# A change to a kernel

A Trainium2 kernel in raw Bass. Each change is traced through the code before it is run; then its result is given, and at the end why.

## The inputs

The reference program's inputs, by name, type and shape:

~~~text
x: float32 [16, 256, 512]
cond_2048: float32 [16, 512]
L0_cond_Wq: float32 [256, 256]
L0_cond_Wo: float32 [256, 256]
L2_cond_W_ih: float32 [512, 1536]
L2_cond_W_hh: float32 [512, 1536]
L2_cond_b_ih: float32 [1536]
L2_cond_b_hh: float32 [1536]
L3_cond_Wq: float32 [256, 256]
L3_cond_Wk: float32 [256, 256]
L3_cond_Wv: float32 [256, 256]
L3_cond_b: float32 [1]
~~~

## The kernel

This version passes the check below. Parts that the changes do not touch are left out, as marked.

~~~python
from contextlib import ExitStack
import math
import concourse.bass as bass
from concourse import mybir
F32 = mybir.dt.float32
BF16 = mybir.dt.bfloat16
F16 = mybir.dt.float16
ACT = mybir.ActivationFunctionType
ALU = mybir.AluOpType
AX_X = mybir.AxisListType.X
P = 128
B, C, T = 16, 256, 512
CC, TC = C // P, T // P
TAPS = 16
PAD = TAPS - 1
GATES = 3
# ... lines 17 to 19 left out
QW = 32
GH = 4
LAST = B - 1
# ... lines 23 to 26 left out
def wait(eng, sem, value):
    if not (isinstance(value, int) and value <= 0):
        eng.wait_ge(sem, value)
# ... lines 30 to 32 left out
class Counts:
    def __init__(self, eng, s, pairs):
        self.s, self.made = s, None
        if not isinstance(s, int):
# ... lines 37 to 39 left out
def active(s, off):
    return not isinstance(s, int) or 0 <= s + off <= LAST
# ... lines 42 to 44 left out
class Ring:
    def __init__(self, tasks, taken, banks, place=None):
        self.tasks, self.taken, self.banks = tasks, taken, banks
# ... lines 48 to 54 left out
    def free(self, eng, s, n):
        m = n
        while True:
# ... lines 58 to 60 left out
            if isinstance(s, int) and s < -2:
# ... lines 62 to 87 left out
def setup_part(nc, g):
    with ExitStack() as ctx:
        sb = lambda name, shape, dt: ctx.enter_context(nc.sbuf_tensor(name, shape, dt))
        sem = lambda name: ctx.enter_context(nc.semaphore(name))
# ... lines 92 to 131 left out
        @block.tensor
        def _(pe):
            pe.wait_ge(ident_ready, 1)
            pe.wait_ge(loaded, 16)
            for k in range(TC):
                last = pe.transpose(g.bank[0][:, k * TAPS:(k + 1) * TAPS], cond_sb[:, k * P:(k + 1) * P],
                                    g.ident[0:B, 0:B])
            last.then_inc(condT_ready, 1)
        @block.vector
        def _(dve):
            dve.wait_ge(loaded, 16)
            count = [0]
            def link(ins):
                count[0] += 1
                ins.then_inc(chain, 1)
                dve.wait_ge(chain, count[0])
            link(dve.tensor_scalar(inv_sb[:, :], cond_sb[:, :], -1.0, 1.0, ALU.mult, ALU.add))
            link(dve.tensor_scalar(rows_sb[:, :], inv_sb[:, :], NEG * math.sqrt(D0), None, ALU.mult))
            dve.wait_ge(condT_ready, 1)
            dve.tensor_copy(g.condT[:, :, :].rearrange("p k b -> p (k b)"), g.bank[0][:, 0:TC * TAPS])\
               .then_inc(rows_ready, 1)
            dve.wait_ge(bias_loaded, 32)
            dve.tensor_tensor(bias_sum[:, :], bias_f[0][:, :], bias_f[1][:, :], ALU.add).then_inc(bias_ready, 1)
# ... lines 155 to 162 stand in the diff
        sb = lambda name, shape, dt: ctx.enter_context(nc.sbuf_tensor(name, shape, dt))
        sem = lambda name: ctx.enter_context(nc.semaphore("l0_" + name))
        probs = sb("l0_probs", [P, 8, 2, T], F32)
        spare = Arena(g.region[:, 4 * TC * TC * GATES * P:])
        xin = spare.take([P, CC, T], F32)
        xres = sb("l0_xres", [P, CC, T], F32)
        mask_bc = Arena(g.region[:, REGION - 2 * T:]).take([P, T], F32)
        qu = spare.take([P, T], F32)
        kq = sb("l0_kq", [P, 2, CC, T], F32)
        v_sb = sb("l0_v", [P, 2, TC, C], F32)
        wq = sb("l0_wq", [P, CC, C], F32)
        wo = sb("l0_wo", [P, CC, C], F32)
        maxes = sb("l0_maxes", [P, 2, TC, GH], F32)
        rest = sb("l0_max_rest", [P, TC, GH], F32)
        spread = sb("l0_max_spread", [P, 2, TC, GH, QW], BF16)
        max_rows = sb("l0_max_rows", [P, 2, T], BF16)
        key_rows = sb("l0_key_rows", [P, 2, T], BF16)
        ctx_sb = sb("l0_ctx", [P, 2, CC, T], F32)
        den_sb = sb("l0_den", [P, T], F32)
        den_c = sb("l0_den_c", [P, H0 * T // P], F32)
        rden_bc = sb("l0_rden", [P, T], F32)
        ones = sb("l0_ones", [P, QW], F32)
        ident_b = sb("l0_ident", [P, P], BF16)
        tiny = sb("l0_tiny", [P, 1], F32)
        w_raw = xres
        pairs, o_ps, d_ps = g.exp_ps + [g.bank45], g.bank[6], g.bank[7]
# ... lines 189 to 195 left out
        kinds = ("st", "max", "q0", "q1", "v0", "v1", "mta", "mtb", "out")
        ready = {k: sem(k + "_ready") for k in kinds}
        taken = {k: sem(k + "_taken") for k in kinds}
        kq_done = [sem("kq0_done"), sem("kq1_done")]
        o_done, d_done, added = sem("o_done"), sem("d_done"), sem("added")
        split_chain, split_done, masks_set = sem("split_chain"), sem("split_done"), [sem("masks_lo_set"), sem("masks_hi_set")]
        o_taken, d_taken = sem("o_taken"), sem("d_taken")
# ... lines 203 to 205 left out
        for slot in range(SLOTS):
            order += [(slot, "st", slot, 0, 16), (slot, "max", slot, 1, 16)]
            for kind, off in (("mtb", 0), ("q1", 1), ("v1", 1), ("mta", 1), ("q0", 2), ("v0", 2), ("out", -1)):
                if AT[kind] == slot:
# ... lines 210 to 216 left out
        def _(sp):
# ... lines 218 to 221 left out
            def load_keys(b, par):
                sp.dma_start(key_rows[3:P:QW, par, :], g.rows[0, bass.ds(b, 1), :].broadcast_to([GH, T])).then_inc(keys_loaded, 16)
            def store_den(grp, count):
                wait(sp, d_taken, count)
                sp.dma_start(g.den_dram[GH * grp:GH * grp + GH, :], den_sb[0:P:QW, :]).then_inc(den_stored, 16)
            def load_rden(grp, count):
                wait(sp, ctx_ready, count)
                for j in range(GH):
                    sp.dma_start(rden_bc[QW * j:QW * j + QW, :],
                                 g.rden_dram[GH * grp + j:GH * grp + j + 1, :].broadcast_to([QW, T]))\
# ... lines 232 to 240 left out
            def step(s, par):
                if isinstance(s, int) and s > LAST:
# ... lines 243 to 246 left out
                if active(s, -1):
                    store_den(1, n(2, 0))
                    wait(sp, den_stored, n(32, 0))
                    sp.dma_start(den_c[:, :], g.den_dram[0:H0, :].rearrange("h (a n) -> (h a) n", n=H0 * T // P))\
                      .then_inc(den_read, 16)
                    wait(sp, recip_done, n(1, 0))
                    wait(sp, rden_loaded, n(128, -128))
                    sp.dma_start(g.rden_dram[0:H0, :].rearrange("h (a n) -> (h a) n", n=H0 * T // P), den_c[:, :])\
                      .then_inc(rden_stored, 16)
                    wait(sp, rden_stored, n(16, 0))
                    load_rden(0, n(2, -2))
                    wait(sp, ready["out"], n(1, -1))
                    if isinstance(s, int) and s == 1:
                        sp.wait_ge(w_turned, 2)
                    sp.dma_start(xres[:, :, :], g.x[bass.ds(s - 1, 1)].rearrange("o (c p) t -> p (o c) t", c=CC))\
                      .then_inc(xres_loaded, 16)
                if active(s, 1):
                    wait(sp, ready["st"], n(16, 0))
                if active(s, 2) and not (isinstance(s, int) and s == -2):
                    wait(sp, ready["q1"], n(1, 2))
                    load_x(s + 2)
                    wait(sp, kq_done[1], n(1, 2))
                    load_mask(s + 2)
                if active(s, 1) and not (isinstance(s, int) and s == -1):
                    load_keys(s + 1, 1 - par)
                if active(s, -1):
                    load_rden(1, n(2, -1))
# ... lines 274 to 279 stand in the diff
            def set_masks(half, kind, b):
                count = b
                if not isinstance(b, int):
                    count = pool.snap(pool.to_reg(b))
                wait(pool, ready[kind], count)
                if not isinstance(b, int):
                    b = pool.snap(pool.to_reg(count + 0))
# ... lines 287 to 305 stand in the diff
        def _(act):
            def evac_max(half, kind, b):
                wait(act, ready[kind], b + 1)
                wait(act, ready["st"], 16 * b - 8 * (1 - half))
                act.activation(max_rows[:, half, :], tasks.bank_of(kind)[:, 0, :].bitcast(BF16)[:, 0:T], ACT.Copy)\
                   .then_inc(taken[kind], 1)
            def evac_q(idx, kind, b):
                wait(act, ready[kind], b + 1)
                wait(act, kq_done[1 - idx], b + idx)
                wait(act, ready["v1" if idx == 0 else "v0"], b + idx)
                act.activation(qu[:, :], tasks.bank_of(kind)[:, 0, :], ACT.Copy).then_inc(taken[kind], 1)
            def evac_v(idx, kind, b, par):
                wait(act, ready[kind], b + 1)
                wait(act, o_done, SEGS * (b - 2) + 4 * (idx + 1))
                act.activation(v_sb[:, par, :, idx * P:idx * P + P],
                               tasks.bank_of(kind)[:, 0, :].rearrange("p (k o) -> p k o", k=TC), ACT.Copy)\
                   .then_inc(taken[kind], 1)
            def load_gru_weights(n):
                if n < 2 * TC * GATES:
                    which, k, slot = n // (TC * GATES), n // GATES % TC, n % GATES
                    w, dram, gate = gru_weights(g)[which], (g.l2_wi, g.l2_wh)[which], (0, 2, 1)[slot]
                    act.dma_start(w[:, k, slot, :], dram[k * P:k * P + P, gate * T:gate * T + T]).then_inc(g.gru_w_loaded, 16)
            def load_gru_biases(j):
                act.wait_ge(kq_done[1], B)
                for slot in range(4):
                    rows = bass.AP(tensor=g.bias_dram.tensor, offset=g.bias_dram.offset + slot * T + j * QW,
                                   ap=[[0, QW], [P, TC], [1, QW]])
                    act.dma_start(g.gru_bias[QW * j:QW * j + QW, slot, :].rearrange("p (c f) -> p c f", c=TC), rows)\
                       .then_inc(g.gru_bias_loaded, 16)
            def evac_sums(s, par, grp):
                wait(act, o_done, SEGS * s + 4 * (grp + 1))
# ... lines 337 to 350 stand in the diff
                    if isinstance(s, int) and s in (0, 1):
                        load_gru_weights(SLOTS * s + slot)
                    if isinstance(s, int) and s == LAST and slot in (3, 5, 7, 11):
# ... lines 354 to 360 stand in the diff
                    if slot == AT["q1"] and active(s, 1):
                        evac_q(1, "q1", s + 1)
                    if slot == AT["v1"] and active(s, 1):
                        evac_v(1, "v1", s + 1, 1 - par)
                    if slot == AT["mta"] and active(s, 1):
# ... lines 366 to 372 stand in the diff
                    if slot == AT["v0"] and active(s, 2):
                        evac_v(0, "v0", s + 2, par)
                    if slot == AT["out"] and active(s, -1):
                        wait(act, ready["out"], s)
                        act.activation(g.x1[:, :, bass.ds(s - 1, 1), PAD:],
                                       tasks.bank_of("out")[:, :, :].rearrange("p i (k o c) -> p (i k) o c", k=2, o=1), ACT.Copy)\
                           .then_inc(taken["out"], 1)
            pipeline(act, step, LAST + 1)
            act.wait_ge(ones_ready, 1)
            act.activation(tiny[:, :], ones[:, 0:1], ACT.Sigmoid)
        @block.vector
        def _(dve):
            dve.memset(key_rows[:, :, :], -1.0).then_inc(rows_set, 1)
            dve.memset(spread[:, :, :, :, :], 0.0).then_inc(spread_set, 1)
            dve.memset(ones[:, :], 1.0).then_inc(ones_ready, 1)
            dve.tensor_copy(ident_b[:, :], g.ident[:, :]).then_inc(ident_set, 1)
            dve.wait_ge(w_turned, 1)
            dve.tensor_copy(wq[:, :, :].rearrange("p c o -> p (c o)"), g.bank[0][:, :]).then_inc(w_taken, 1)
            dve.wait_ge(w_turned, 2)
            dve.tensor_copy(wo[:, :, :].rearrange("p c o -> p (c o)"), g.bank[1][:, :]).then_inc(w_taken, 1)
            def split(half, kind, b):
                n = 2 * b + half
                m = maxes[:, half, :, :]
                part = lambda i: spread[:, half, :, :, i]
# ... lines 397 to 400 left out
                dve.tensor_tensor(rest[:, :, :], m, part(0), ALU.subtract).then_inc(split_chain, 1)
                wait(dve, split_chain, 4 * n + 2)
                dve.tensor_copy(part(1), rest[:, :, :]).then_inc(split_chain, 1)
                wait(dve, split_chain, 4 * n + 3)
                dve.tensor_tensor(rest[:, :, :], rest[:, :, :], part(1), ALU.subtract).then_inc(split_chain, 1)
                wait(dve, split_chain, 4 * n + 4)
                dve.tensor_copy(part(2), rest[:, :, :]).then_inc(split_done, 1)
            first = first_chunk(g)
            CONV = TAPS * TC
            def conv_tap(bs, m, before):
                k, tt = m // TC, m % TC
                tap = (k - 1) % TAPS
                acc = first[:, tt, bs, :]
                more = acc
                if k == 0:
                    more = g.x1[:, tt, bs, PAD:PAD + CW]
                else:
                    wait(dve, conv_done, before + m - TC + 1)
                dve.scalar_tensor_tensor(out=acc, in0=g.x1[:, tt, bs, tap:tap + CW], scalar=g.condT[:, tt, tap:tap + 1], in1=more,
                                         op0=ALU.mult, op1=ALU.add).then_inc(conv_done, 1)
            def conv_early(slot):
                if slot == 0:
                    dve.wait_ge(taken["out"], B - 2)
# ... lines 424 to 430 stand in the diff
            def scale_last(grp):
                dve.wait_ge(d_taken, 2 * LAST + grp + 1)
                dve.wait_ge(o_taken, 2 * LAST + grp + 1)
                dve.tensor_tensor(ctx_sb[:, LAST % 2, grp, :], ctx_sb[:, LAST % 2, grp, :], den_sb[:, :], ALU.mult).then_inc(ctx_ready, 1)
            def step(s, par):
                for slot in range(SLOTS):
                    if active(s, 1):
                        half, qt, hp = max_tile(slot)
                        wait(dve, ready["max"], 16 * (s + 1) + slot + 1)
                        if slot % 8 == 0:
                            wait(dve, split_done, 2 * s + half + 1)
                        dve.tensor_reduce(maxes[:, half, qt, 2 * hp:2 * hp + 2], tasks.bank_of("max", slot)[:, :, :], AX_X, ALU.max)\
                           .then_inc(taken["max"], 1)
                        if slot % 8 == 7:
                            split(half, "mtb" if half else "mta", s + 1)
                    for kind, idx, off in (("q1", 1, 1), ("q0", 0, 2)):
                        if slot == AT[kind] and active(s, off):
                            b = s + off
                            wait(dve, taken[kind], b + 1)
                            wait(dve, mask_loaded, 16 * (b + 1))
                            wait(dve, ready["st"], 16 * (b - 2) + 8 * (idx + 1))
                            dve.tensor_tensor(kq[:, par if idx == 0 else 1 - par, idx, :], qu[:, :], mask_bc[:, :], ALU.mult)\
                               .then_inc(kq_done[idx], 1)
                    if isinstance(s, int) and (s, slot) in ((LAST, 10), (LAST + 1, 2)):
                        invert_last(s - LAST)
                    if isinstance(s, int) and (s, slot) in ((LAST, 13), (LAST + 1, 2)):
                        scale_last(s - LAST)
                    if isinstance(s, int) and s > LAST:
                        conv_early(SLOTS * (s - LAST) + slot)
                        continue
                    if slot == AT["reciprocal"] and active(s, -1):
                        wait(dve, den_read, 16 * s)
                        dve.reciprocal(den_c[:, :], den_c[:, :]).then_inc(recip_done, 1)
                    if slot in SCALE and active(s, -1):
                        grp = SCALE.index(slot)
                        wait(dve, rden_loaded, 16 * GH * (2 * (s - 1) + grp + 1))
                        wait(dve, o_taken, 2 * (s - 1) + grp + 1)
                        dve.tensor_tensor(ctx_sb[:, 1 - par, grp, :], ctx_sb[:, 1 - par, grp, :], rden_bc[:, :], ALU.mult)\
                           .then_inc(ctx_ready, 1)
                    if isinstance(s, int) and s >= LAST:
                        conv_early(SLOTS * (s - LAST) + slot)
            pipeline(dve, step, LAST + 1)
            dve.wait_ge(taken["out"], B)
            for m in range(CONV):
                conv_tap(slice(B - 2, B), m, CONV)
        @block.tensor
        def _(pe):
            keep_busy(pe, g, o_ps, 12)
            pe.wait_ge(w_loaded, 32)
            for n in range(2):
                for m in range(CC):
                    for c in range(CC):
# ... lines 483 to 489 left out
            def products(s, par, slot):
                seg, hp = slot // 2, slot % 2
                grp, kt = seg // 4, seg % 4
                half, qt, mp = max_tile(slot)
                at = {kind: next(n for n, t in enumerate(tasks.tasks) if t[1] == kind and t[2] == slot) for kind in ("st", "max")}
                if active(s, 0):
                    if slot % 8 == 0:
                        wait(pe, taken["mtb" if grp else "mta"], s + 1)
                        wait(pe, keys_loaded, 16 * (s + 1))
                    tasks.free(pe, s, at["st"])
                    for i in range(2):
                        row = QW * (2 * hp + i)
                        pe.matmul(tasks.bank(at["st"])[:, i, :], key_rows[row:row + NPART, par, kt * P:kt * P + P],
                                  max_rows[row:row + NPART, grp, :], start=True, stop=False)
                if active(s, 1):
                    if slot % 8 == 0:
                        wait(pe, kq_done[half], s + 2)
                    tasks.free(pe, s, at["max"])
                    for i in range(2):
                        rows = slice(QW * (2 * mp + i), QW * (2 * mp + i) + QW)
                        last = pe.matmul(tasks.bank(at["max"])[:, i, :], kq[rows, 1 - par, half, qt * P:qt * P + P],
                                         kq[rows, 1 - par, half, :], start=True, stop=True)
                    last.then_inc(ready["max"], 1)
                if active(s, 0):
                    for i in range(2):
                        rows = slice(QW * (2 * hp + i), QW * (2 * hp + i) + QW)
                        last = pe.matmul(tasks.bank(at["st"])[:, i, :], kq[rows, par, grp, kt * P:kt * P + P], kq[rows, par, grp, :],
                                         start=False, stop=True)
                    last.then_inc(ready["st"], 1)
            def weighted_sums(s, par, seg):
                grp, kt = seg // 4, seg % 4
                wait(pe, taken["st"], 16 * s + 2 * seg + 2)
                if kt == 0:
                    wait(pe, taken["v1" if grp else "v0"], s + 1)
                    wait(pe, o_taken, 2 * s + grp)
                for j in range(GH):
                    h = GH * grp + j
# ... lines 527 to 547 stand in the diff
                if kind in ("q0", "q1"):
                    idx, b = (0, s + 2) if kind == "q0" else (1, s + 1)
                    wait(pe, x_loaded, 16 * (b + 1))
                    for c in range(CC):
                        last = pe.matmul(out[:, 0, :], wq[:, c, idx * P:idx * P + P], xin[:, c, :],
                                         start=(c == 0), stop=(c == CC - 1))
                if kind in ("v0", "v1"):
                    q, b = ("q0", s + 2) if kind == "v0" else ("q1", s + 1)
                    wait(pe, taken[q], b + 1)
                    for kt in range(TC):
                        last = pe.transpose(out[:, 0, kt * P:kt * P + P], qu[:, kt * P:kt * P + P], g.ident[:, :])
                if kind in ("mta", "mtb"):
                    half, b = (0, s + 1) if kind == "mta" else (1, s)
                    wait(pe, split_done, 2 * b + half + 1)
                    wait(pe, masks_set[half], b + 1)
                    turned = out[:, 0, :].bitcast(BF16)
                    for qt in range(TC):
                        last = pe.transpose(turned[:, qt * P:qt * P + P], spread[:, half, qt, :, :].rearrange("p h c -> p (h c)"),
                                            ident_b[:, :])
                if kind == "out":
                    wait(pe, ctx_ready, 2 * s)
                    wait(pe, xres_loaded, 16 * s)
                    for k in range(TC):
                        ts = slice(k * P, k * P + P)
                        o = out[:, k // 2, k % 2 * C:k % 2 * C + C]
                        for c in range(CC):
                            pe.matmul(o, ctx_sb[:, 1 - par, c, ts], wo[:, c, :], start=(c == 0), stop=(c == CC - 1))
                        for c in range(CC):
                            last = pe.matmul(out[:, k // 2, k % 2 * C + c * P:k % 2 * C + c * P + P], xres[:, c, ts], g.ident[:, :],
                                             is_transpose=True, start=False, stop=True, skip_group_check=True)
                last.then_inc(ready[kind], 1)
            def step(s, par):
                for slot in range(SLOTS):
                    products(s, par, slot)
                    if isinstance(s, int) and s == -1:
                        keep_busy(pe, g, o_ps, 2)
                    if isinstance(s, int) and s > LAST and slot == AT["out"]:
                        pe.wait_ge(o_taken, 2 * B)
                        keep_busy(pe, g, o_ps, 20)
                    for n, (_, kind, idx, off, per) in tasks.at(slot):
                        if kind not in ("st", "max") and active(s, off):
                            tasks.free(pe, s, n)
                            task(s, par, n, kind)
                    seg = slot // 2 - 1
                    if slot % 2 == 0 and seg >= 0 and active(s, 0):
# ... lines 593 to 602 stand in the diff
            for par in range(2):
                for first, slots in ((0, slice(0, 1)), (2, slice(1, 3)), (4, slice(3, 4))):
                    pe.matmul(g.bank[first + par][:, 0:(slots.stop - slots.start) * P], g.ident[:, :],
                              g.gru_bias[:, slots, :].rearrange("p a n -> p (a n)"), start=True, stop=True, skip_group_check=True)
def gru_part(nc, g):
    G2 = 2 * P
    HALF = B
    SWAP = [(i + HALF) % QW for i in range(QW)]
    with ExitStack() as ctx:
        sb = lambda name, shape, dt: ctx.enter_context(nc.sbuf_tensor(name, shape, dt))
        sem = lambda name: ctx.enter_context(nc.semaphore("gru_" + name))
        wi, wh = gru_weights(g)
        x_st = sb("gru_x_st", [P, 2, TC, 2, B], F32)
        hT = sb("gru_hT", [P, 2, TC, QW + HALF], F32)
        h_swap = sb("gru_h_swap", [P, P], F32)
        bias = g.gru_bias
        r_sb, z_sb, n_sb = sb("gru_r", [P, P], F32), sb("gru_z", [P, P], F32), sb("gru_n", [P, P], F32)
        m_sb, d_sb, e_sb, h_sb = (sb("gru_" + k, [P, P], F32) for k in ("m", "d", "e", "h"))
        r_ps, n_ps, z_ps = [g.bank[0], g.bank[1]], [g.bank[2], g.bank[3]], [g.bank[4], g.bank[5]]
        a_ps = g.bank[7]
        biased, h_set, h0_loaded, hT0_ready = sem("biased"), sem("h_set"), sem("h0_loaded"), sem("hT0_ready")
        x_ready, x_used = sem("x_ready"), sem("x_used")
        r_in, n_in, z_in = sem("r_ready"), sem("n_ready"), sem("z_ready")
        r_done, z_done, n_done = sem("r_done"), sem("z_done"), sem("n_done")
        m_done, a_done, d_done, e_done, h_done = (sem(k + "_done") for k in ("m", "a", "d", "e", "h"))
        copied = sem("copied")
        swap_done, hT_ready, added = sem("swap_done"), sem("hT_ready"), sem("added")
# ... lines 630 to 636 left out
        def _(sp):
            sp.wait_ge(h_set, 1)
            for j in range(TC):
                sp.dma_start(h_swap[QW * j:QW * j + HALF, :].rearrange("p (c f) -> p c f", c=TC), group_of(g.cond, j)).then_inc(h0_loaded, 16)
# ... lines 641 to 643 left out
        def _(pool):
# ... lines 645 to 648 left out
            def add(t, p):
                q = 1 - p
                if isinstance(t, int):
# ... lines 652 to 656 left out
                pool.tensor_tensor(dst, dst, hT[:, q, :, HALF:QW], ALU.add).then_inc(added, 1)
            def pair_steps(pair, par, more=True, last=False):
# ... lines 659 to 662 left out
                for p in range(2):
                    add(2 * pair + p, p)
# ... lines 665 to 672 left out
            pool.tensor_copy(hT[:, 0, :, HALF:QW], g.condT[:, :, :]).then_inc(hT0_ready, 1)
# ... lines 674 to 686 left out
        def _(pe):
            pe.wait_ge(g.gru_w_loaded, 16 * 2 * TC * GATES)
            def feed(pair, par, gate, ks):
                out = (r_ps[par], n_ps[par], z_ps[par])[gate]
                if 0 in ks:
                    if gate == 0:
                        wait(pe, x_ready, pair + 1)
                    if not (isinstance(pair, int) and pair < 2):
                        wait(pe, biased, GATES * (pair - 2) + gate + 1)
                for k in ks:
                    for j in range(TC):
                        last = pe.matmul(out[QW * j:QW * j + QW, 0:P], x_st[:, par, k, :, :],
# ... lines 699 to 701 left out
            def recur(t, p, par):
                rows = HALF if p == 0 else QW
                state = slice(QW - rows, QW)
                gates = ((r_ps[par], slice(0, P), 0, r_in), (n_ps[par], slice(P, 2 * P), 1, n_in), (z_ps[par], slice(0, P), 2, z_in))
                def products(which, ks):
                    out, cols, gate, done = which
                    for k in ks:
                        for j in range(TC):
                            last = pe.matmul(out[QW * j:QW * j + rows, cols], hT[:, p, k, state],
# ... lines 711 to 730 left out
        def _(act):
# ... lines 732 to 740 left out
            def step(pair, par, more=None):
# ... lines 742 to 754 left out
                if not (isinstance(pair, int) and pair + 2 >= N // 2):
# ... lines 756 to 767 left out
        def _(dve):
            dve.memset(h_swap[:, :], 0.0).then_inc(h_set, 1)
            def conv_tap(n, m):
# ... lines 771 to 777 left out
                dve.scalar_tensor_tensor(out=acc, in0=src, scalar=g.condT[:, tt, tap:tap + 1], in1=acc,
                                         op0=ALU.mult, op1=ALU.add).then_inc(conv_done, 1)
            def greatest(n, tt):
                if n == CHUNKS - 1:
                    wait(dve, conv_done, CONV * n)
                else:
                    wait(dve, added, CW * (n + 1))
# ... lines 785 to 787 left out
            def step(pair, par, taps, after=()):
                gates = n_ps[par]
                for p in range(2):
# ... lines 791 to 796 left out
                    dve.tensor_tensor(a_ps[:, 0:P], gates[:, 0:P], m_sb[:, :], ALU.add).then_inc(a_done, 1)
                    if not (isinstance(t, int) and t == 0):
# ... lines 799 to 801 left out
                    dve.tensor_tensor(d_sb[:, :], h_swap[:, :], n_sb[:, :], ALU.subtract).then_inc(d_done, 1)
                    wait(dve, d_done, t + 1)
# ... lines 804 to 806 left out
                    for half in range(2):
                        cols = slice(2 * QW * half, 2 * QW * half + 2 * QW)
                        dve.tensor_tensor(h_sb[:, cols], n_sb[:, cols], e_sb[:, cols], ALU.add).then_inc(h_done, 1)
                        if half == 0:
                            wait(dve, added, t - 1)
                        wait(dve, h_done, 2 * t + half + 1)
                        dve.transpose(hT[:, 1 - p, 2 * half:2 * half + 2, (1 - p) * HALF:(1 - p) * HALF + QW],
                                      h_sb[:, cols].rearrange("p (c f) -> p c f", f=QW)).then_inc(hT_ready, 1)
# ... lines 815 to 826 left out
            dve.tensor_scalar(tap1[:, :, :], g.condT[:, :, TAPS - 1:TAPS], 1.0, None, ALU.add).then_inc(copied, 1)
# ... lines 828 to 833 left out
def l3_part(nc, g):
# ... lines 835 to 839 left out
    SEGS = 16
    GROUPS, HH = H3 // GH, H3 // 2
    LOADS = 6
    AT = {("xn", 0): ((2, 2),), ("mtb", 0): ((4, 0),), ("xn", 1): ((6, 2),), ("q", 0): ((8, 2), (10, 2)), ("q", 1): ((12, 2), (14, 2)),
          ("k", 0): ((16, 2), (18, 2)), ("mta", 0): ((20, 1),), ("k", 1): ((22, 2), (24, 2)), ("v", 0): ((26, 1), (28, 1)),
# ... lines 845 to 852 left out
    with ExitStack() as ctx:
        sb = lambda name, shape, dt: ctx.enter_context(nc.sbuf_tensor(name, shape, dt))
        sem = lambda name: ctx.enter_context(nc.semaphore("l3_" + name))
        stack = g.region[:, 0:REGION // 2].bitcast(F16).rearrange("p (a w h t) -> p a w h t", a=2, w=2, h=HH)
        arena, spare = Arena(g.early), Arena(g.region[:, REGION // 2:4 * TC * TC * GATES * P])
        probs = spare.take([P, 4, 2, T], F32)
# ... lines 859 to 861 left out
        first = Arena(g.region[:, 4 * TC * TC * GATES * P + 2 * 3 * CC * C:])
        kq = [where.take([P, CC, T], F32) for where in (first, arena)]
        parts = [where.take([P, 2, CC, T], F16) for where in (first, arena)]
# ... lines 865 to 896 left out
        kinds = ("max", "xn", "q", "k", "v", "mta", "mtb")
        ready = {k: sem(k + "_ready") for k in kinds}
        taken = {k: sem(k + "_taken") for k in kinds}
# ... lines 900 to 912 left out
        PER = {"xn": 2, "q": 2, "k": 2, "v": 2, "mta": 1, "mtb": 1}
        def tile_at(slot):
            return (slot - FIRST) % SLOTS, 0 if slot < FIRST else 1
        def parts_at(slot):
            return [(kind, idx, part, part == len(AT[kind, idx]) - 1, off) for kind, idx in AT
                    for part, (at, off) in enumerate(AT[kind, idx]) if at == slot]
        order = [entry for slot in range(SLOTS) for entry in ((slot, "st", slot, 0, SLOTS), (slot, "max", *tile_at(slot), SLOTS))]
        taken["st"] = exp_done
        ring = Ring(order, taken, pairs, [n % 3 for n in range(2 * SLOTS - 1)] + [1])
        first_parts = sorted((AT[kind, idx][0], kind, idx) for kind, idx in AT)
# ... lines 923 to 925 left out
        def _(sp):
            def load_stack(s, par, half, before):
                hs = slice(HH // 2 * half, HH // 2 * half + HH // 2)
                wait(sp, stack_loaded[half], before)
# ... lines 930 to 946 left out
            def store_den(par, grp, count):
                wait(sp, o_taken, count)
                sp.dma_start(g.den_dram[GH * grp:GH * grp + GH, :], o_sb[D3:P:QW, par, grp, :]).then_inc(den_stored, 16)
# ... lines 950 to 955 left out
            def load_rden(grp, count):
                wait(sp, scaled, count)
                for j in range(GH):
                    h = GH * grp + j
                    sp.dma_start(rden_bc[QW * j:QW * j + D3, grp % 2, :], g.rden_dram[h:h + 1, :].broadcast_to([D3, T]))\
                      .then_inc(rden_loaded[grp % 2], 16)
            def load_x3(s, grp, stored, count):
                wait(sp, x3_stored, stored)
                wait(sp, out_stored[grp % 2], count)
                for j in range(GH):
                    h = GH * grp + j
                    sp.dma_start(out_sb[QW * j:QW * j + D3, grp % 2, :],
                                 g.x3_dram[bass.ds(s, 1), h * D3:h * D3 + D3, :].rearrange("o r n -> (o r) n"))\
                      .then_inc(x3_loaded[grp % 2], 16)
            def store_out(s, grp, count):
                wait(sp, scaled, count)
                for j in range(GH):
                    h = GH * grp + j
                    sp.dma_start(g.out[bass.ds(s, 1), h * D3:h * D3 + D3, :].rearrange("o r n -> (o r) n"),
                                 out_sb[QW * j:QW * j + D3, grp % 2, :]).then_inc(out_stored[grp % 2], 16)
            def load_last_x3(grp):
                for j in range(GH):
                    h = GH * grp + j
                    sp.dma_start(out_last[grp][QW * j:QW * j + D3, :],
                                 g.x3_dram[LAST:LAST + 1, h * D3:h * D3 + D3, :].rearrange("o r n -> (o r) n"))\
                      .then_inc(last_x3, 16)
            def store_last(grp):
                sp.wait_ge(last_scaled, grp + 1)
                for j in range(GH):
                    h = GH * grp + j
                    sp.dma_start(g.out[LAST:LAST + 1, h * D3:h * D3 + D3, :].rearrange("o r n -> (o r) n"),
                                 out_last[grp][QW * j:QW * j + D3, :]).then_inc(last_stored, 16)
# ... lines 988 to 1022 left out
            def step(s, par):
                if isinstance(s, int) and s >= LAST:
# ... lines 1025 to 1101 left out
            for done in out_stored:
                sp.wait_ge(done, 16 * GH * 2 * LAST)
            sp.wait_ge(last_stored, 16 * H3)
        @block.gpsimd
        def _(pool):
# ... lines 1107 to 1114 left out
            def split_max(n, kind, need):
                wait(pool, taken[kind], need)
                wait(pool, mrow_stored, 16 * n)
                pool.tensor_tensor(max_parts[:, 0, :], neg_max[:, :], zeros[:, :], ALU.add).then_inc(mp_chain, 1)
# ... lines 1119 to 1124 left out
            def finish(s, par, grp):
                wait(pool, rden_loaded[grp % 2], 16 * GH * (2 * s + grp // 2 + 1))
# ... lines 1127 to 1129 left out
                wait(pool, x3_loaded[grp % 2], 16 * GH * (2 * s + grp // 2 + 1))
                pool.tensor_tensor(out_sb[:, grp % 2, :], out_sb[:, grp % 2, :], o_sb[:, par, grp, :], ALU.add).then_inc(scaled, 1)
# ... lines 1132 to 1134 left out
            def step(s, par):
                if isinstance(s, int) and s > LAST:
                    return
                if active(s, 0):
                    split_max(2 * s + 1, "mtb", s + 1)
# ... lines 1140 to 1146 left out
                if active(s, 1):
                    split_max(2 * (s + 1), "mta", s + 2)
# ... lines 1149 to 1154 left out
        def _(act):
# ... lines 1156 to 1159 left out
            def evac_sums(s, par, grp):
                wait(act, pv_done, SEGS * s + 4 * (grp + 1))
# ... lines 1162 to 1165 left out
            def evac(s, par, kind, idx):
# ... lines 1167 to 1175 left out
                if kind == "v":
                    b, to = (s + 1, 1 - par) if idx == 0 else (s, par)
                    wait(act, ready["v"], 2 * b + idx + 1)
                    wait(act, pv_done, SEGS * (b - 1))
                    act.activation(v_sb[:, to, 2 * idx:2 * idx + 2, :, 0:D3].rearrange("p k h d -> p (k h) d"),
                                   task_ps[:, :].rearrange("p (n d) -> p n d", d=D3), ACT.Copy).then_inc(taken["v"], 1)
                if kind == "mta":
                    evac_max(2 * (s + 1), "mta", s + 2)
                if kind == "mtb":
                    evac_max(2 * s + 1, "mtb", s + 1)
            def step(s, par):
                for slot in range(SLOTS):
                    seg, hp = slot // 2, slot % 2
                    if active(s, 0):
                        wait(act, st_ready, SLOTS * s + slot + 1)
                        wait(act, pv_done, SEGS * s + seg - 1)
                        act.activation(probs[:, 2 * (seg % 2) + hp, :, :], pairs[ring.place[2 * slot]][:, :, :], ACT.Exp, scale=factors[:, 2:3])\
# ... lines 1193 to 1211 left out
        def _(dve):
            dve.memset(o_ps[:, :], 0.0).then_inc(o_const, 1)
            dve.tensor_copy(sel.rearrange("p (j f) -> p j f", j=GH), g.ident[:, D3:P:QW].rearrange("p (j o) -> p j o", o=1).broadcast_to([P, GH, QW]))\
# ... lines 1215 to 1222 left out
            def finish_last(grp):
                dve.wait_ge(den_spread, grp + 1)
                wait(dve, last_chain, 2 * grp)
                dve.reciprocal(rden_last, task_ps[:, :]).then_inc(last_chain, 1)
# ... lines 1227 to 1230 left out
                dve.tensor_tensor(out_last[grp], out_last[grp], o_sb[:, LAST % 2, grp, :], ALU.add).then_inc(last_scaled, 1)
            def step(s, par):
                for slot in range(SLOTS):
# ... lines 1234 to 1236 left out
                    for idx in range(CC):
                        if AT["k", idx][-1][0] == slot and active(s, 2):
# ... lines 1239 to 1243 left out
                    if isinstance(s, int) and (s, slot) in LAST_OUT:
                        finish_last(LAST_OUT.index((s, slot)))
                    if slot == RECIPROCAL and active(s, -1) and not (isinstance(s, int) and s > LAST):
                        wait(dve, den_read, 16 * s)
                        dve.reciprocal(den_c[:, :], den_c[:, :]).then_inc(recip_done, 1)
                    tile, off = tile_at(slot)
                    if active(s, off):
                        head, qt = 2 * (tile // TC), tile % TC
                        half = head // HH
                        if tile % 16 == 0:
                            wait(dve, ready["mta" if half == 0 else "mtb"], s + off)
# ... lines 1255 to 1261 left out
            for w in range(2):
                dve.tensor_reduce(cols[:, 1 + 2 * w:3 + 2 * w], w_raw[:, w, :, :], AX_X, ALU.add, apply_absolute_value=True)\
# ... lines 1264 to 1275 left out
            link(dve.scalar_tensor_tensor(out=bound[:, 6:7], in0=bound[:, 0:1], scalar=1.0, in1=bound[:, 5:6], op0=ALU.add, op1=ALU.mult))
            link(dve.scalar_tensor_tensor(out=bound[:, 7:8], in0=b_sb[0:1, 0:1], scalar=-1.0, in1=b_sb[0:1, 0:1], op0=ALU.mult, op1=ALU.max))
            link(dve.scalar_tensor_tensor(out=bound[:, 6:7], in0=bound[:, 7:8], scalar=1.0, in1=bound[:, 6:7], op0=ALU.max, op1=ALU.max))
            link(dve.reciprocal(bound[:, 7:8], bound[:, 6:7]))
# ... lines 1280 to 1288 left out
            link(dve.tensor_scalar(rows_sb[:, 0, :], cond_sb[:, :], LOW, -LOW, ALU.mult, ALU.add))
# ... lines 1290 to 1296 left out
        def _(pe):
# ... lines 1298 to 1318 left out
            def scores(s, par, slot):
                seg, hp = slot // 2, slot % 2
                grp, kt = seg // 4, seg % 4
# ... lines 1322 to 1325 left out
                for hf in range(2):
                    rows = slice(HALF * hf, HALF * hf + KALL)
                    last = pe.matmul(pairs[ring.place[2 * slot]][:, hf, :], stack[rows, par, 0, 2 * grp + hp, kt * P:kt * P + P],
                                     stack[rows, par, 1, 2 * grp + hp, :], start=True, stop=True)
                last.then_inc(st_ready, 1)
            def weighted_sums(s, par, seg):
                grp, kt = seg // 4, seg % 4
                wait(pe, exp_done, SLOTS * s + 2 * seg + 2)
                if seg == 0:
# ... lines 1335 to 1337 left out
                for j in range(GH):
                    last = pe.matmul(o_ps[QW * j:QW * j + VW, :], v_sb[:, par, kt, GH * grp + j, :],
                                     probs[:, 2 * (seg % 2) + j // 2, j % 2, :], start=(kt == 0), stop=(kt == TC - 1))
                last.then_inc(pv_done, 1)
            def maxima(s, par, slot):
# ... lines 1343 to 1345 left out
                if isinstance(s, int) and s == -1 and tile == 0:
# ... lines 1347 to 1355 left out
            def task(s, par, kind, idx, part, done, off):
# ... lines 1357 to 1374 left out
                if kind in ("mta", "mtb"):
                    half, b = (0, s + 1) if kind == "mta" else (1, s)
# ... lines 1377 to 1381 left out
            def spread_den(grp):
                if grp == 0:
                    pe.wait_ge(o_const, 2)
                    pe.wait_ge(taken["mtb"], B)
# ... lines 1386 to 1389 left out
            def step(s, par):
                for slot in range(SLOTS):
# ... lines 1392 to 1398 left out
                    if slot % 2:
                        seg = slot // 2 - 1
                        if seg >= 0 and active(s, 0):
                            weighted_sums(s, par, seg)
                        if seg < 0 and active(s, -1):
                            weighted_sums(s - 1, 1 - par, SEGS - 1)
                    if isinstance(s, int) and (s, slot) in LAST_OUT:
                        spread_den(LAST_OUT.index((s, slot)))
            pipeline(pe, step, LAST + 1)
def build(nc, x, cond, l0_wq, l0_wo, l2_wi, l2_wh, l2_bi, l2_bh, l3_wq, l3_wk, l3_wv, l3_b, out):
# ... lines 1409 to 1423 left out
    with ExitStack() as ctx:
        g.region = ctx.enter_context(nc.sbuf_tensor("region", [P, REGION], BF16))
# ... lines 1426 to 1434 left out
        g.exp_ps = [ctx.enter_context(nc.psum_tensor(f"exp_ps{i}", [P, 2, T], F32)) for i in range(2)]
        g.bank = [g.exp_ps[i // 2][:, i % 2, :] for i in range(4)]
        g.bank45 = ctx.enter_context(nc.psum_tensor("bank45", [P, 2, T], F32))
        g.bank += [g.bank45[:, i, :] for i in range(2)]
        g.bank += [ctx.enter_context(nc.psum_tensor(f"bank{i}", [P, T], F32))[:, :] for i in range(6, 8)]
# ... lines 1440 to 1460 left out
~~~

## The check

Each version is built for the chip and then run in the instruction-level simulator with its race detector on. The run must end, and the outputs must be finite and agree with the reference within bounds. A version can fail by a data race, a semaphore race, a deadlock, NaN or inf, wrong values, a read of memory that it has not written, or a refusal by the build. The simulator fills memory that was never written with NaN and refuses most reads of bytes that still belong to an earlier tile.

## Change 1, to the kernel above

~~~diff
--- before.py
+++ after.py
@@ -155,8 +155,8 @@
 def l0_part(nc, g):
     scale = 1.0 / math.sqrt(D0)
     SLOTS = 16
-    AT = {"mtb": 1, "q1": 3, "v1": 5, "mta": 10, "q0": 11, "v0": 13, "out": 15, "reciprocal": 5, "sums": 10}
-    SCALE = (9, 12)
+    AT = {"mtb": 1, "q1": 3, "v1": 5, "mta": 10, "q0": 11, "v0": 13, "out": 15, "reciprocal": 7, "sums": 10}
+    SCALE = (11, 13)
     SEGS = 8
     NPART = 4
     with ExitStack() as ctx:
@@ -274,6 +274,8 @@
                 if active(s, 0) and not (isinstance(s, int) and s == LAST):
                     store_den(0, n(2, 1))
             pipeline(sp, step, LAST + 1)
+        def sums_made(s, seg, hp):
+            return 12 * s + 6 * (seg // 4) + 2 * (seg % 4 - 1) + hp + 1
         @block.gpsimd
         def _(pool):
             pool.memset(g.x1[:, :, :, 0:PAD], 0.0).then_inc(pad_set, 1)
@@ -287,19 +289,20 @@
                 pool.tensor_copy(spread[:, half, :, :, 3:4],
                                  g.condT[:, :, bass.ds(b, 1)].rearrange("p k (o u) -> p k o u", u=1).broadcast_to([P, TC, GH, 1]))\
                     .then_inc(masks_set[half], 1)
-            def add_tiles(s, n, hp):
-                first, second = 2 * (2 * n % 4) + hp, 2 * ((2 * n + 1) % 4) + hp
-                wait(pool, taken["st"], 16 * s + 2 * (2 * n + 1) + hp + 1)
-                wait(pool, o_done, SEGS * s + 2 * n + 1)
-                pool.tensor_tensor(probs[:, first, :, :], probs[:, first, :, :], probs[:, second, :, :], ALU.add).then_inc(added, 1)
+            def add_tiles(s, seg, hp):
+                own, before = 2 * (seg % 4) + hp, 2 * (seg % 4 - 1) + hp
+                wait(pool, o_done, SEGS * s + seg + 1)
+                if seg % 4 > 1:
+                    wait(pool, added, sums_made(s, seg - 1, hp))
+                pool.tensor_tensor(probs[:, own, :, :], probs[:, own, :, :], probs[:, before, :, :], ALU.add).then_inc(added, 1)
             def step(s, par):
                 if active(s, 1):
                     set_masks(0, "mta", s + 1)
                     set_masks(1, "mtb", s + 1)
-                if active(s, 0) and not (isinstance(s, int) and s == LAST):
-                    for n in range(SEGS // 2):
-                        for hp in range(2):
-                            add_tiles(s, n, hp)
+                if active(s, 0) and s != LAST:
+                    for seg in range(SEGS):
+                        for hp in range(2 if seg % 4 else 0):
+                            add_tiles(s, seg, hp)
             pool.wait_ge(spread_set, 1)
             pipeline(pool, step, LAST + 1)
         @block.scalar
@@ -337,14 +340,19 @@
                 wait(act, ready["out"], s - 1)
                 act.activation(ctx_sb[:, par, grp, :], o_ps[:, :], ACT.Copy).then_inc(o_taken, 1)
             def evac_den(s, grp):
-                wait(act, d_done, SEGS // 2 * s + 2 * (grp + 1))
+                wait(act, d_done, 2 * s + grp + 1)
                 wait(act, den_stored, 16 * (2 * s + grp))
                 act.activation(den_sb[:, :], d_ps[:, :], ACT.Copy).then_inc(d_taken, 1)
             def step(s, par):
                 for slot in range(SLOTS):
                     seg, hp = slot // 2, slot % 2
                     if active(s, 0):
-                        wait(act, d_done, SEGS // 2 * s + seg // 2 - 1)
+                        if s == LAST and seg >= 4:
+                            wait(act, d_done, 2 * s + seg // 2 - 1)
+                        elif seg % 4 == 3:
+                            wait(act, d_done, 2 * s + seg // 4)
+                        else:
+                            wait(act, added, sums_made(s if seg >= 4 else s - 1, (seg + 4) % 8 + 1, hp))
                         wait(act, ready["st"], 16 * s + slot + 1)
                         act.activation(probs[:, 2 * (seg % 4) + hp, :, :], tasks.bank_of("st", slot)[:, :, :], ACT.Exp, scale=scale)\
                            .then_inc(taken["st"], 1)
@@ -354,7 +362,7 @@
                         load_gru_biases((3, 5, 7, 11).index(slot))
                     if slot == 1 and active(s, -1):
                         evac_sums(s - 1, 1 - par, 1)
-                    if slot == 2 and active(s, -1) and not (isinstance(s, int) and s > LAST):
+                    if slot == 4 and active(s, -1) and s <= LAST:
                         evac_den(s - 1, 1)
                     if slot == AT["mtb"] and active(s, 0):
                         evac_max(1, "mtb", s)
@@ -366,7 +374,7 @@
                         evac_max(0, "mta", s + 1)
                     if slot == AT["sums"] - 1 and active(s, 0):
                         evac_sums(s, par, 0)
-                    if slot == AT["sums"] and active(s, 0) and not (isinstance(s, int) and s == LAST):
+                    if slot == 12 and active(s, 0) and s != LAST:
                         evac_den(s, 0)
                     if slot == AT["q0"] and active(s, 2):
                         evac_q(0, "q0", s + 2)
@@ -424,7 +432,7 @@
                 for m in range(min(3 * slot, CONV), min(3 * slot + 3, CONV)):
                     conv_tap(slice(0, B - 2), m, 0)
             def invert_last(grp):
-                dve.wait_ge(d_done, SEGS // 2 * LAST + 2 * (grp + 1))
+                dve.wait_ge(d_done, 2 * LAST + 2 * (grp + 1))
                 dve.wait_ge(den_stored, 16 * 2 * LAST)
                 wait(dve, ctx_ready, 2 * LAST + grp if grp else 0)
                 dve.reciprocal(den_sb[:, :], d_ps[:, :]).then_inc(d_taken, 1)
@@ -527,21 +535,21 @@
                     last = pe.matmul(o_ps[QW * j:QW * j + QW, :], v_sb[:, par, kt, h * D0:h * D0 + D0],
                                      probs[:, 2 * (seg % 4) + j // 2, j % 2, :], start=(kt == 0), stop=(kt == TC - 1))
                 last.then_inc(o_done, 1)
-            def denominators(s, n):
+            def denominators(s, grp):
+                wait(pe, added, sums_made(s, 4 * grp + 3, 1))
+                wait(pe, d_taken, 2 * s + grp)
+                for j in range(GH):
+                    last = pe.matmul(d_ps[QW * j:QW * j + QW, :], ones[:, :], probs[:, 6 + j // 2, j % 2, :], start=True, stop=True)
+                last.then_inc(d_done, 1)
+            def denominators_last(n):
                 grp = n // 2
                 if n % 2 == 0:
-                    wait(pe, d_taken, 2 * s + grp)
-                if isinstance(s, int) and s == LAST:
-                    wait(pe, taken["st"], 16 * s + 4 * n + 4)
-                    for seg in (2 * n, 2 * n + 1):
-                        for j in range(GH):
-                            last = pe.matmul(d_ps[QW * j:QW * j + QW, :], ones[:, :], probs[:, 2 * (seg % 4) + j // 2, j % 2, :],
-                                             start=(seg % 4 == 0), stop=(seg % 4 == 3))
-                else:
-                    wait(pe, added, SEGS * s + 2 * n + 2)
+                    pe.wait_ge(d_taken, 2 * LAST + grp)
+                pe.wait_ge(taken["st"], 16 * LAST + 4 * n + 4)
+                for seg in (2 * n, 2 * n + 1):
                     for j in range(GH):
-                        last = pe.matmul(d_ps[QW * j:QW * j + QW, :], ones[:, :], probs[:, 2 * (2 * n % 4) + j // 2, j % 2, :],
-                                         start=(n % 2 == 0), stop=(n % 2 == 1))
+                        last = pe.matmul(d_ps[QW * j:QW * j + QW, :], ones[:, :], probs[:, 2 * (seg % 4) + j // 2, j % 2, :],
+                                         start=(seg % 4 == 0), stop=(seg % 4 == 3))
                 last.then_inc(d_done, 1)
             def task(s, par, n, kind):
                 out = tasks.bank(n)
@@ -593,10 +601,14 @@
                         weighted_sums(s, par, seg)
                     if slot % 2 == 0 and seg < 0 and active(s, -1):
                         weighted_sums(s - 1, 1 - par, SEGS - 1)
-                    if slot % 4 == 1 and slot > 1 and active(s, 0):
-                        denominators(s, (slot - 5) // 4)
-                    if slot == 1 and active(s, -1):
-                        denominators(s - 1, SEGS // 2 - 1)
+                    if slot == 3 and active(s, -1) and s <= LAST:
+                        denominators(s - 1, 1)
+                    if slot == 11 and active(s, 0) and s != LAST:
+                        denominators(s, 0)
+                    if slot % 4 == 1 and slot > 1 and s == LAST:
+                        denominators_last((slot - 5) // 4)
+                    if slot == 1 and s == LAST + 1:
+                        denominators_last(3)
             pipeline(pe, step, LAST + 1)
             pe.wait_ge(g.gru_bias_loaded, 16 * 4 * TC)
             pe.wait_ge(taken["out"], B)
~~~

### Trace

1. Hunks, in order.
 - `AT["reciprocal"]` 5→7 and `SCALE` (9, 12)→(11, 13): DVE slots; `den_c`, `ctx_sb`, `recip_done`, `ctx_ready`.
 - New `sums_made`: a numbering of `added`.
 - `add_tiles`: running sums in `probs`, 12 per sample; `added`, `o_done`.
 - `evac_den` wait and the exp waits: `d_done`, `added`.
 - `evac_den` moves to slots 4 and 12: `den_sb`, `d_ps` (bank 7).
 - `invert_last`: `d_done` count.
 - `denominators` and `denominators_last`: `d_ps`, `d_done`, `d_taken`.
 - PE calls at slots 3 and 11, and 5, 9, 13 plus slot 1 for the last sample.

2. Numbering of `added`. Pool walks seg 1, 2, 3 then 5, 6, 7, with hp 0, 1. `12 * s + 6 * (seg // 4) + 2 * (seg % 4 - 1) + hp + 1` at s=0 gives 1,2 / 3,4 / 5,6 / 7,8 / 9,10 / 11,12. This is the issue order, 12 per sample, so each value means its own add.

3. Are the sums ordered against their readers? At seg 2, hp 0: own = 4, before = 2. `wait(pool, o_done, SEGS * s + seg + 1)` is 8s+3, so PE has read tiles 0 to 5, and PE itself had waited `taken["st"]` for the exps. The chained sum in tile 2 is waited for by `added` ≥ 12s+1. At seg 1, tile 0 is a plain exp. The operands are SBUF F32, legal on GpSimd. Closed.

4. Can an exp overwrite a tile still needed? Seg 0 of s waits `sums_made(s - 1, 5, hp)`, the add that reads tile 0+hp. Seg 1 waits for add 6, seg 2 for add 7, seg 4 for add 1 of s, seg 5 for 2, seg 6 for 3. Seg 3 waits `d_done` ≥ 2s, seg 7 waits 2s+1, and those matmuls are the last readers of tiles 6 and 7. At s=0 the added values for seg 0 to 2 reach at most -12+6+4+1+1 = 0, which `wait` skips. For LAST, seg 4 and 5 wait 2·15+1 = 31 and seg 6 and 7 wait 32: `denominators_last(0)` and `(1)`, which read tiles 0–3 and 4–7. Closed.

5. `d_done` and `d_taken`. Samples 0 to 14 give two increments each, 30 in all; LAST adds four. `evac_den(s, 0)` waits 2s+1 and `evac_den(s, 1)` waits 2s+2. `invert_last(0)` waits 32 and `invert_last(1)` waits 34. `denominators(s, 0)` waits `d_taken` 2s and `denominators(s - 1, 1)` waits 2s-1; `denominators_last(0)` waits 30. Each matmul group writes a different 32-partition quadrant with `start=True`, so no group clears another's bits. Closed.

6. A cycle? In step s, PE slot 3 needs `added` 12s, which needs `o_done` 8s from PE slot 0, and `d_taken` 2s-1 from ACT slot 12 of s-1. ACT slot 4 then needs `d_done` 2s. SP stores, DVE slot 7 reciprocates, SP loads group 0, x and the mask; DVE slot 11 needs the mask and `rden_loaded`, both after DVE slot 7. `load_rden(1, n(2, -1))` waits the slot 11 scale, then DVE slot 13 runs, then PE's `out` at slot 15. ACT slot 12 needs PE slot 11, and PE slot 11 needs ACT slot 4. Pool's `set_masks` for s+1 needs mtb of s, at PE slot 1. No cycle appears. The ring's body is left out.

7. Comparisons such as `s <= LAST` and `s == LAST` now lack `isinstance(s, int)`. What they give when s is not an int is behaviour of the builder that no printed line settles; nothing is rested on it.

8. The moved `SCALE` slots against the last-sample slots. `scale_last` runs at `((LAST, 13), (LAST + 1, 2))`, and its block stands before the `if slot in SCALE` block. Formerly the scales of sample LAST-1 stood at slots 9 and 12, both before slot 13. Which comes first now at s = 15, slot 13?
 - Slot 11: `SCALE` group 0 of sample 14; `ctx_ready` becomes 2·14+1 = 29.
 - Slot 13, first: `scale_last(0)`, on sample 15's group 0; `ctx_ready` becomes 30.
 - Slot 13, then: `SCALE` group 1 of sample 14; `ctx_ready` becomes 31.

9. Who relies on 30 meaning sample 14 complete? PE's `out` at s = 15: `wait(pe, ctx_ready, 2 * s)`, that is 30, then `pe.matmul(o, ctx_sb[:, 1 - par, c, ts], wo[:, c, :], ...)` for c = 0 and 1. The value 30 arrives from `scale_last(0)`, before the multiply that rewrites `ctx_sb[:, 1 - par, 1, :]`. So PE's read of c = 1 is unordered with that DVE write.

10. Does another wait order them? `scale_last(0)` waits `d_taken` 31 and `o_taken` 31, from DVE's own `invert_last(0)` and ACT's slot 9 evacuation; neither follows the group 1 scale. `xres_loaded` 16·15 comes from SP before `load_rden(1, ...)`. At s = 15 `active(s, 1)` is false, so no max tiles pass from DVE to PE. ACT's exps at slots 14 and 15 wait on `d_done` and `ready["st"]`, PE's own. The visible waits leave the pair open. The Trainium skill's overview says engines run in parallel and synchronize only through semaphores, so slot 15 on PE is not later than slot 13 on DVE by itself. The group 1 scale also waits for `rden_loaded` 16·4·30, a DMA round trip after slot 11.

11. Remaining counts. `invert_last(1)` waits `ctx_ready` 31, now from the group 1 scale; `scale_last(0)` precedes it on DVE, so it still holds. `out` at s = 16 waits 32, which is `scale_last(1)`, after all the others. `load_rden(1)` at s = 15 waits 29, the slot 11 scale. Only the wait for 30 changes meaning.

12. Weighing. The running sums, exp waits and denominator counts close. The fault is the order at s = 15, slot 13: `ctx_ready` 30 no longer covers the group 1 scale of sample 14, so PE reads `ctx_sb` while DVE's rewrite is unordered. A race detector should report it whatever the timing; unscaled values would be its consequence on a schedule where PE reads early. The forecast is a data race on `ctx_sb`, with the unguarded comparisons as a lesser uncertainty.

Verdict before the run: it fails with a data race (chance of passing: 7 in 100).

### Result

The version failed with a data race.

~~~text
RaceCondition: Single-core race (core 0)
READ(l0_ctx) without proper synchronization with prior op WRITE(l0_ctx) which is DVE instruction #544, but this READ is only synchronized with DVE instructions through #543.
Prior Instruction I-3643 : DVE TensorTensor wait:S[l0_o_taken]>=30 out=[dt.float32@l0_ctx_set+512:[[2048, 128], [1, 512]]] in=[dt.float32@l0_ctx_set+512:[[2048, 128], [1, 512]], dt.float32@l0_rden_set:[[512, 128], [1, 512]]] op=AluOpType.mult  update:S[l0_ctx_ready]++1
Current Instruction I-7748 :  PE Matmult out=[dt.float32@bank45_set:[[1024, 128], [1, 256]]] in=[dt.float32@l0_wo_set+256:[[512, 128], [1, 256]], dt.float32@l0_ctx_set+512:[[2048, 128], [1, 128]]] start_tensor_calc=False stop_tensor_calc=True tile_size=(128, 128) tile_position=(0, 0) 
~~~

## Trying a fix

Steps 8 to 10 found this: `o_taken` >= 30 and `l0_ctx` offset 512 mark sample 14's group 1 multiply, #544; the matmul is covered through #543, `scale_last(0)`. The repair can make that multiply raise `ctx_ready` to 30; delaying `scale_last(0)` one slot keeps `SCALE`.

~~~diff
--- before.py
+++ after.py
@@ -462,5 +462,5 @@
                     if isinstance(s, int) and (s, slot) in ((LAST, 10), (LAST + 1, 2)):
                         invert_last(s - LAST)
-                    if isinstance(s, int) and (s, slot) in ((LAST, 13), (LAST + 1, 2)):
+                    if isinstance(s, int) and (s, slot) in ((LAST, 14), (LAST + 1, 2)):
                         scale_last(s - LAST)
                     if isinstance(s, int) and s > LAST:
~~~

Sample 14's scales now give `ctx_ready` 29 and 30, so `out` at s = 15 waits for both. `scale_last(0)` gives 31 at slot 14, which `invert_last(1)` needs only in the next step, and `scale_last(1)` still gives 32. No wait visible between slots 13 and 14 needs the delayed multiply, so no cycle is expected. The remaining risk is a later fault that this race hid, in the tail or a left-out line. Chance of passing: 88 in 100.

The patched version passed the check.

The pass confirms the order that the forecast counted: sample 14's scales give `ctx_ready` 29 and 30, then `scale_last(0)` gives 31. It shows no second fault behind the race, in the simulator; the patched version was not run on a chip. The patch cures the fault and keeps `SCALE = (11, 13)`. It gives up one slot: `scale_last(0)` now follows the slot 13 call of `conv_early`.

## Why change 1 failed

DVE raises `ctx_ready` in issue order, and a wait for a count names whichever increment came in that place; that rule comes from the code. With `SCALE = (9, 12)` both scales of sample 14 stood before slot 13, so 30 named the second of them. The Trainium skill's architecture page says engines synchronize only through semaphores and calls unsynced access a real hazard.

On a chip, then, PE could read unscaled sums too (not run).

The trace in hindsight. The trace's forecast was right. Steps 8 to 10 decided it: 29, 30, 31 at slots 11, 13, 13, and no other visible wait ordering PE's c = 1 read. Step 11 has one false phrase, "Only the wait for 30 changes meaning". `invert_last(1)`'s wait for 31 changes too: it is met by the group 1 scale instead of `scale_last(0)`, harmless because `scale_last(0)` comes earlier on DVE, as that step itself says. Step 6 leaned on the left-out ring body and on `n`, whose definition is not printed. The patched version's pass settles, for the simulator, step 6's cycle question, and shows that step 7's unguarded `s == LAST` does no harm in this kernel.

To carry over. When a change moves an instruction that increments a counting semaphore, list that semaphore's increments in code order for each kind of iteration, first, middle and last, special cases included, and check which one each waited value now names.
